# A change to a kernel

A Trainium2 kernel in raw Bass. Each change is traced through the code before it is run; then its result is given, and at the end why.

## The inputs

From the reference program:

~~~python
kernel_name = 'mk_gnn_resnorm_d2_gnn_r32_5ffcd7'
_drawn_inputs = setup_inputs
def setup_inputs(seed: int=0):
    np.random.seed(seed)
    _w = jnp.asarray
    def _rec_inputs():
        import jax
        import jax.numpy as jnp
        _gk = jax.random.key(seed)
        x = -0.000202 + 1 * jax.random.normal(jax.random.fold_in(_gk, 1), (3125, 128), jnp.float32)
        _s = jax.random.randint(jax.random.fold_in(_gk, 2), (50000,), 0, 3125, jnp.int32)
        _d = jax.random.randint(jax.random.fold_in(_gk, 3), (50000,), 0, 3125, jnp.int32)
        _loop = jnp.arange(3125, dtype=jnp.int32)
        src = jnp.concatenate([_s, _d, _loop])
        dst = jnp.concatenate([_d, _s, _loop])
        _o = jnp.argsort(dst, stable=True)
        src = src[_o]
        dst = dst[_o]
        return (x, src, dst)
    x, src, dst = _rec_inputs()
    def _L0_gnn_setup():
        import jax, jax.numpy as jnp
        import numpy as np
        K = 3
        ALPHA = 0.5
        key = jax.random.key(seed)
        k1, k2, k3, k4 = jax.random.split(key, 4)
        N, E, D_IN, D_OUT = (50000, 20000, 128, 128)
        h = jax.random.normal(k1, (N, D_IN), dtype=jnp.float32)
        W = jax.random.normal(k2, (D_OUT, D_IN), dtype=jnp.float32) * (1.0 / np.sqrt(D_IN))
        src = jax.random.randint(k3, (E,), 0, N, dtype=jnp.int64)
        dst = jax.random.randint(k4, (E,), 0, N, dtype=jnp.int64)
        return {'h': h, 'W': W, 'src': src, 'dst': dst}
    _L0_gnn_all = _L0_gnn_setup()
    _L0_gnn_in = {k: v for k, v in _L0_gnn_all.items() if k in ('W',)}
    del _L0_gnn_all
    def _L1_gnn_setup():
        import jax, jax.numpy as jnp
        import numpy as np
        N_NODES = 50000
        N_EDGES = 25000
        H = 128
        LN_EPS = 1e-05
        key = jax.random.key(seed)
        ks = jax.random.split(key, 8)
        x = jax.random.normal(ks[0], (N_NODES, H), dtype=jnp.float32)
        edge_index = jax.random.randint(ks[1], (2, N_EDGES), 0, N_NODES, dtype=jnp.int64)
        W1 = jax.random.normal(ks[2], (2 * H, H), dtype=jnp.float32) * 0.02
        b1 = jnp.zeros((H,), dtype=jnp.float32)
        W2 = jax.random.normal(ks[3], (H, 1), dtype=jnp.float32) * 0.02
        b2 = jnp.zeros((1,), dtype=jnp.float32)
        gamma = jnp.ones((H,), dtype=jnp.float32)
        beta = jnp.zeros((H,), dtype=jnp.float32)
        return {'x': x, 'edge_index': edge_index, 'W1': W1, 'b1': b1, 'W2': W2, 'b2': b2, 'gamma': gamma, 'beta': beta}
    _L1_gnn_all = _L1_gnn_setup()
    _L1_gnn_in = {k: v for k, v in _L1_gnn_all.items() if k in ('W1', 'b1', 'W2', 'b2', 'gamma', 'beta')}
    del _L1_gnn_all
    return {'x': x, 'src': src, 'dst': dst, 'L0_gnn_W': _L0_gnn_in['W'], 'L1_gnn_W1': _L1_gnn_in['W1'], 'L1_gnn_b1': _L1_gnn_in['b1'], 'L1_gnn_W2': _L1_gnn_in['W2'], 'L1_gnn_b2': _L1_gnn_in['b2'], 'L1_gnn_gamma': _L1_gnn_in['gamma'], 'L1_gnn_beta': _L1_gnn_in['beta']}
def setup_inputs(seed=0):
    import zlib
    import numpy as np
    out = dict(_drawn_inputs(seed))
    spreads = {'L1_gnn_b1': (0.0, 0.8), 'L1_gnn_gamma': (1.0, 0.2), 'L1_gnn_beta': (0.0, 0.1)}
    factors = {'L1_gnn_W1': 5.882, 'L1_gnn_W2': 5.657}
    for name, (base, spread) in spreads.items():
        noise = np.random.default_rng([zlib.crc32(name.encode()), seed]).standard_normal(out[name].shape)
        drawn = base * np.exp(spread * noise) if base else spread * noise
        out[name] = jnp.asarray(drawn.astype(out[name].dtype))
    for name, factor in factors.items():
        out[name] = (out[name] * factor).astype(out[name].dtype)
    return out
~~~

## The kernel

This version passes the check below. Parts that the changes do not touch are left out, as marked.

~~~python
import concourse.bass as bass
from concourse import mybir
from contextlib import ExitStack
def gnn_kernel(nc, x, src, dst, w0, w1, b1, w2, b2, gamma, beta, out):
    f32, i32 = mybir.dt.float32, mybir.dt.int32
    f16, f8 = mybir.dt.float16, mybir.dt.float8e4
    ALU, ACT = mybir.AluOpType, mybir.ActivationFunctionType
    ET = mybir.EngineType
    P = 128
    N, D = x.shape
    E = src.shape[0]
    NB = -(-N // P)
    NPAD = NB * P
    JW = 20
    CODES = NB * JW
    TPB = 4
    BPS = 4
    TPS = TPB * BPS
    BE = TPB * P
    SB = -(-E // (TPS * P))
    T = SB * TPS
    NBAT = SB * BPS
    TILES = -(-E // P)
    BATCHES = -(-TILES // TPB)
    TB = -(-T // P)
# ... lines 26 to 32 stand in the diff
    assert D == P and CODES <= 512 and NB % 2 == 1 and SB % 2 == 1 and N + QR <= NPAD and SB >= 9
# ... lines 34 to 42 stand in the diff
        return min(TPB, TILES - b * TPB) if isinstance(b, int) else TPB
    def batches_in(n):
        return min(BPS, BATCHES - n * BPS) if isinstance(n, int) else BPS
    ctx = ExitStack()
    with ctx:
        def sb(name, shape, dt):
            return ctx.enter_context(nc.sbuf_tensor(name, shape, dt))
        def sem(name):
            return ctx.enter_context(nc.semaphore(name))
        bank = [ctx.enter_context(nc.psum_tensor(f"bank{i}", [P, 512], f32)) for i in range(8)]
# ... lines 53 to 55 left out
        hx_words = sb("hx", [P, max(NB * D, 3 * TB * P)], f32)
# ... lines 57 to 59 left out
        UW = 2 * D + 2
        u0_words, u1_words = (sb(f"U{k}", [P, max(NB * UW // 2, 2 * TB * P)], f32) for k in range(2))
        U = [u[:, 0:NB * UW // 2].bitcast(f16).rearrange("p (b k) -> p b k", k=UW)
             for u in (u0_words, u1_words)]
        u8 = mybir.dt.uint8
        region = sb("region", [P, max(NB * NPAD // 4, 2 * TPS * 2 * D + 8192)], f32)
        count = region[:, 0:NB * NPAD // 4].bitcast(f8).rearrange("p (h d) -> p h d", h=NB)
        count_bytes = region[:, 0:NB * NPAD // 4].bitcast(u8).rearrange("p (h d) -> p h d", h=NB)
        def carve(block, taken, sizes, dt=f32):
            words = 1
            for n in sizes:
                words *= n
            view = block[:, taken[0]:taken[0] + words]
            taken[0] += words
            view = view.bitcast(dt) if dt != f32 else view
            if len(sizes) == 1:
                return view
            if len(sizes) == 2:
                return view.rearrange("p (a b) -> p a b", b=sizes[1])
            return view.rearrange("p (a b c) -> p a b c", b=sizes[1], c=sizes[2])
        aggT = sb("aggT", [P, max(NPAD, TB * P)], f32)
        taken = [0]
# ... lines 82 to 90 left out
        taken = [0]
# ... lines 92 to 99 left out
        s_sums = aggT[:, 0:NPAD].rearrange("p (b k) -> p b k", k=D)
        rows = carve(ys_words, [0], [2, TB, P], i32)
        ints = carve(u1_words, [0], [2, TB * P], i32)
        rowf = carve(hx_words, [0], [3, TB * P])
        colf = carve(aggT, [0], [TB * P])
        tbase = carve(u1_words, [0], [T])
# ... lines 106 to 111 stand in the diff
        pass_on = sb("pass_on", [P, NBAT], f16)
        offi = sb("offi", [1, T], i32)
        jT = sb("jT", [P, T], f32)
        idx = sb("idx", [P, T], i32)
        basebc = sb("basebc", [P, NBAT], f32)
        base = {k: sb(f"base{k}", [1, NBAT + 4], i32) for k in (0, 2)}
        rowid = sb("rowid", [P, SB], f32)
        step_f = sb("step_f", [P, NBAT], f32)
# ... lines 120 to 126 stand in the diff
        eps = sb("eps", [P, 1], f32)
        w0s = sb("w0s", [P, D], f32)
        w0T = sb("w0T", [P, D], f32)
        w1s = sb("w1s", [P, 2, D], f32)
        vec = sb("vec", [P, 4, D], f32)
        B1, W2, GAMMA, BETA = range(4)
# ... lines 133 to 141 stand in the diff
        su = sb("su", [P, NB], f32)
        sh = sb("sh", [P, NB], f32)
        indeg = sb("indeg", [P, NB], f32)
        irt = sb("irt", [P, NB], f32)
        nin = sb("nin", [P, NB], f32)
        c1 = sb("c1", [P, NB], f32)
        c3 = sb("c3", [P, NB], f32)
# ... lines 149 to 157 left out
        inow = [sb(f"inow{i}", [P, TPS], i32) for i in range(2)]
        zs = [sb(f"zs{i}", [P, TPB], f32) for i in range(2)]
        ws = [sb(f"ws{i}", [P, TPB], f32) for i in range(2)]
        ohW = [sb(f"ohW{i}", [P, TPB, JW], f32) for i in range(2)]
        fbn = [[sb(f"fbn{r}{i}", [P, GROUP, 6], f32) for i in range(2)] for r in range(2)]
        fmv = [[sb(f"fmv{r}{i}", [P, GROUP, 2], f32) for i in range(2)] for r in range(2)]
# ... lines 164 to 174 stand in the diff
        verdict = sb("verdict", [P, 2], f32)
        verdict_sums = sb("verdict_sums", [P, 2], f32)
# ... lines 177 to 185 left out
        count_zeroed = sem("count_zeroed")
# ... lines 187 to 191 left out
        base_ready = sem("base_ready")
        tbase_ready = sem("tbase_ready")
        low_ready = sem("low_ready")
        code_ready = sem("code_ready")
        high_ready = sem("high_ready")
# ... lines 197 to 203 stand in the diff
        scaled = sem("scaled")
        upper_ready = sem("upper_ready")
# ... lines 206 to 225 left out
        gathered = [sem(f"gathered{i}") for i in range(2 * BPS)]
# ... lines 227 to 267 left out
        def chained(eng, name, before, length):
            done = [0]
            def link(ins=None):
                if ins is None:
                    assert done[0] == length, (name, done[0])
                    return
                done[0] += 1
                ins.then_inc(chain[name], 1)
                eng.wait_ge(chain[name], before + done[0])
            return link
        def load_four(engine, table, n, most, four=BPS):
            _, vals = nc.values_load_multi_w_load_instructions(
                table[0:1, bass.ds(n * four, four)], engines=[engine], min_val=0, max_val=most,
                skip_runtime_bounds_check_because="targets lie in 0..N-1, padding is N, places are clamped")
            return vals
        def in_pairs(eng, body, first, end, peeled=1):
# ... lines 284 to 289 left out
        def over_supers(eng, body):
            body(0)
            with eng.Fori(1, SB - 1, 1) as n:
                body(n)
            body(SB - 1)
        def hold(eng, n):
            if not is_static(n):
                eng.nop(nofuse=True)
        def blk(a, b):
            return a[:, bass.ds(b, 1), :].rearrange("p o k -> p (o k)")
        def is_static(n):
            return isinstance(n, int)
# ... lines 302 to 323 left out
        def _(sp):
            whole, full = E // (P * P), (E % (P * P)) // P
            at = whole * P * P
            sp.wait_ge(pads_set, 2)
            for a, ap in enumerate((src, dst)):
# ... lines 329 to 334 left out
                if E % P:
                    sp.dma_start(rows[full:full + 1, a, whole, 0:E % P],
                                 ap[at + full * P:E].rearrange("(p i) -> p i", p=1)).then_inc(idx_loaded, 16)
# ... lines 338 to 341 left out
            sp.dma_start(xs[0:N - whole * P, whole, :], x[whole * P:N, :]).then_inc(x_loaded, 16)
# ... lines 343 to 349 left out
            def tables(c, p):
                if not (is_static(c) and c >= NB):
                    sp.wait_ge(y_ready, c + 1)
                    hold(sp, c)
                    sp.dma_start(src_table[bass.ds(c * P, P), D:2 * D], blk(ys, c)).then_inc(y_tabled, 16)
# ... lines 355 to 358 left out
                sp.dma_start(src_table[bass.ds((c - 2) * P, P), 0:D], Ps[p][:, :]).then_inc(p_tabled[p], 16)
                sp.wait_ge(q_ready, c - 1)
                hold(sp, c)
                sp.dma_start(tgt_table[bass.ds((c - 2) * P, P), :], Qs[p][:, :]).then_inc(q_tabled[p], 16)
# ... lines 363 to 367 left out
            def window(n, p):
                if not (is_static(n) and n < 2):
                    sp.wait_ge(ohT_ready, n - 1)
                    hold(sp, n)
                    sp.wait_ge(s_psum, (n - 1) * BPS)
                    hold(sp, n)
                first = load_four(ET.SP, base[0], n, N)
# ... lines 375 to 377 left out
                for q in range(batches_in(n)):
                    at = n * (BPS * BE) + q * BE
# ... lines 380 to 398 left out
            with where_needed(sp):
# ... lines 400 to 402 left out
                def general_tables(b):
                    sp.wait_ge(s_rows_ready, b + 1)
                    hold(sp, b)
                    here = bass.ds(b * P, P)
                    sp.dma_start(src_table[here, 0:D], Ps[0][:, :]).then_inc(s_rows_tabled, 16)
                    sp.dma_start(src_table[here, D:2 * D], t1[0][:, :]).then_inc(s_rows_tabled, 16)
                    sp.dma_start(tgt_table[here, :], Qs[0][:, :]).then_inc(s_rows_tabled, 16)
                over_blocks(sp, general_tables)
                def general_store(b):
# ... lines 412 to 414 left out
                    sp.dma_start(out[bass.ds(b * P, size), :], res[0][0:size, 0, :]).then_inc(s_stored, 16)
# ... lines 416 to 418 left out
        def _(g):
            nc.gpsimd.memset(rows[:, 0, E // (P * P):TB, :], NPAD).then_inc(pads_set, 1)
            nc.gpsimd.memset(rows[:, 1, E // (P * P):TB, :], N).then_inc(pads_set, 1)
            nc.gpsimd.memset(xs[:, NB - 1, :], 0.0).then_inc(pads_set, 1)
            nc.gpsimd.memset(ident[:, :], 0.0).then_inc(ident_zero, 1)
            nc.gpsimd.iota(iota[:, :], pattern=[[1, 512]], base=0, channel_multiplier=0,
                           allow_small_or_imprecise_dtypes=True)
# ... lines 426 to 454 stand in the diff
                  .then_inc(hx_ready, 1)
            nc.gpsimd.memset(aggT[:, 0:NPAD], 0.0).then_inc(sums_zeroed, 1)
# ... lines 457 to 459 left out
            def gather(n, p):
                g.wait_ge(inow_ready, n + 1)
                for i in range(tiles_in(n)):
                    q = i // TPB
                    if i % TPB == 0 and not (is_static(n) and n < 2):
                        g.wait_ge(agg_psum, (n - 2) * BPS + q + 1)
                        hold(g, n)
                    nc.gpsimd.indirect_dma_start(
                        out=G[:, p * TPS + i, :], out_offset=None, in_=src_table,
                        in_offset=bass.IndirectOffsetOnAxis(ap=inow[p][:, i:i + 1], axis=0))\
                        .then_inc(gathered[p * BPS + q], 16)
# ... lines 471 to 483 left out
            with where_needed(g):
# ... lines 485 to 487 left out
                for k in (HOP1, HOP2, HOP3, ATTENTION):
# ... lines 489 to 492 left out
                    def general_gather(t):
                        g.wait_ge(s_tile_done, k * TILES + t)
# ... lines 495 to 497 left out
                        g.wait_ge(s_listed, (k - HOP1) * TILES + t + 1)
# ... lines 499 to 504 left out
                        if k == ATTENTION:
                            nc.gpsimd.indirect_dma_start(
                                out=s_targets[:, :], out_offset=None, in_=tgt_table,
                                in_offset=bass.IndirectOffsetOnAxis(ap=s_list[:, 1:2], axis=0))\
                                .then_inc(s_gathered[k - HOP1], 16)
                    over_tiles(g, general_gather)
# ... lines 511 to 517 stand in the diff
            nc.vector.tensor_single_scalar(ints[:, 0, :], r[:, 0, :], 7, ALU.logical_shift_right)
            nc.vector.tensor_copy(rowf[:, 2, :], r[:, 1, :])
            link(nc.vector.tensor_single_scalar(ints[:, 1, :], r[:, 0, :], P - 1, ALU.bitwise_and))
            nc.vector.tensor_copy(rowf[:, 0:2, :], ints[:, :, :]).then_inc(rowf_ready, 1)
            for k in base:
# ... lines 523 to 536 left out
            nc.vector.memset(apart[:, NBAT - 1:NBAT], 1.0)
            link(nc.vector.tensor_tensor(by_batch(offs), by_batch(tbase), base_of, ALU.subtract))
            nc.vector.tensor_tensor(step_f[:, 1:NBAT], basebc[:, 1:NBAT], basebc[:, 0:NBAT - 1], ALU.subtract)
            link(nc.vector.tensor_scalar_min(offs[:, :], offs[:, :], float(OFF_MAX)))
# ... lines 541 to 548 stand in the diff
            dve.wait_ge(base_ready, 1)
            dve.wait_ge(consts_set, 1)
            def one_hot(to, values, width, pairs):
                return nc.vector.tensor_tensor(
                    to, twice[:, 0:width, :].unsqueeze(1).broadcast_to([P, pairs, width, 2]),
                    values.rearrange("p (a t) -> p a t", t=2).unsqueeze(2).broadcast_to([P, pairs, width, 2]),
                    ALU.is_equal)
            def onehots(n):
                for h in range(batches_in(n) // 2):
                    if not (is_static(n) and n == 0):
                        dve.wait_ge(group_done, 2 * n + h - 1)
# ... lines 560 to 567 stand in the diff
                link = chained(dve, "s_set", 1, 10)
                dve.wait_ge(chain["s_set"], 1)
# ... lines 570 to 578 left out
                for k in PASSES:
                    def tile(t):
                        if not (k == 0 and is_static(t) and t == 0):
                            dve.wait_ge(s_tile_done, k * TILES + t)
                        if k == ATTENTION:
# ... lines 584 to 586 left out
                            nc.vector.scalar_tensor_tensor(
                                out=t2[0][:, :], in0=t1[0][:, :], scalar=0.0, in1=vec[:, W2, :], op0=ALU.max,
                                op1=ALU.mult, accum_out=zs[0][:, 0:1]).then_inc(s_score_ready, 1)
# ... lines 590 to 592 left out
                        ends = s_src if k == OUT_DEGREE else s_dst
# ... lines 594 to 596 left out
                    dve.wait_ge(s_tile_done, (k + 1) * TILES)
                    if k in (OUT_DEGREE, IN_DEGREE):
                        into, root, norm = (deg, rt, nout) if k == OUT_DEGREE else (indeg, irt, nin)
# ... lines 600 to 654 left out
            def normalise(link, roots, to):
                link(nc.vector.bn_stats(bns[:, :], v[:, :]))
                hold(dve, roots)
                link(nc.vector.bn_aggr(mv[:, 0:2], bns[:, :]))
                nc.vector.tensor_copy(mv[:, 2:3], mv[:, 1:2]).then_inc(s_root_asked, 1)
                dve.wait_ge(s_root_ready, roots + 1)
# ... lines 661 to 667 stand in the diff
            dve.wait_ge(x_loaded, 32)
            def low_part(g):
                b0, b_end = GROUPS[g]
                dve.wait_ge(upper_ready, g + 1)
                nc.vector.tensor_tensor(U[0][:, b0:b_end, D:2 * D], hx[:, b0:b_end, :], U[0][:, b0:b_end, 0:D],
                                        ALU.subtract).then_inc(u_ready, b_end - b0)
# ... lines 674 to 680 left out
            def scaled_sums(k, b, p, factor, plus, link):
# ... lines 682 to 684 left out
                nc.vector.scalar_tensor_tensor(
                    out=t2[p][:, :], in0=ps[:, 0:D], scalar=factor, in1=t1[p][:, :], op0=ALU.mult,
                    op1=ALU.add).then_inc(hop_drained, 1)
# ... lines 688 to 693 left out
            def hop0(c, p):
                norms, features = not (is_static(c) and c >= NB), not (is_static(c) and c == 0)
                here, last = bass.ds(c, 1), bass.ds(c - 1, 1)
                begin = not features
                link = chained(dve, "hop0", c * 2 + (not begin), 2 + begin)
                if norms:
# ... lines 700 to 702 left out
                    norm = nc.vector.tensor_scalar_max(nin[:, here], irt[:, here], 1.0)
# ... lines 704 to 710 left out
                if norms:
                    hold(dve, c)
                    norm = nc.vector.reciprocal(nin[:, here], nin[:, here])
                if features:
                    u = blk(U[1], c - 1)
# ... lines 716 to 723 stand in the diff
                    feature.then_inc(u_ready, 1)
                    dve.wait_ge(u_ready, NB + c)
                else:
                    link(norm)
# ... lines 728 to 733 left out
            def hop2(c, p):
                drain, norm, product = c, c - 1, c - 3
                if not (is_static(c) and c >= NB):
                    link = chained(dve, "hop2", drain, 1)
# ... lines 738 to 740 left out
                    scaled_sums(2, drain, p, c3[:, bass.ds(drain, 1)], blk(xs, drain), link)
# ... lines 742 to 748 left out
                if normed:
                    link = chained(dve, "norm", norm * 3, 3)
                    dve.wait_ge(v_psum, norm + 1)
# ... lines 752 to 755 left out
                    dve.wait_ge(dev_ready, norm + 1)
                    link(nc.vector.reciprocal(mv[:, 3:4], mv[:, 2:3]))
                    nc.vector.tensor_scalar(blk(ys, norm), v[:, :], mv[:, 0:1], mv[:, 3:4], ALU.subtract,
                                            ALU.mult).then_inc(y_ready, 1)
                    dve.wait_ge(y_ready, norm + 1)
            dve.wait_ge(w_loaded, 16 * 7)
            in_pairs(dve, hop0, 0, NB, 3)
# ... lines 763 to 769 stand in the diff
            for q in range(BPS):
                nc.vector.tensor_scalar(rowid[q * QR:(q + 1) * QR, :], basebc[q * QR:(q + 1) * QR, q:NBAT:BPS],
                                        place[q * QR:(q + 1) * QR, 0:1], float(-q * QR), ALU.add, ALU.add)
# ... lines 773 to 775 left out
            def scores(n, p, q):
# ... lines 777 to 779 left out
                dve.wait_ge(gathered[p * BPS + q], 32 * (n - p) + 16 * m)
                nc.vector.tensor_tensor(
                    S[q % 2][:, 0:m, :], bank[q % 2][:, 0:m * P].rearrange("p (t k) -> p t k", t=m),
                    G[:, p * TPS + q * TPB:p * TPS + q * TPB + m, 0:D], ALU.add).then_inc(s_done, 1)
# ... lines 784 to 790 left out
            def weigh(n, p, q):
# ... lines 792 to 796 left out
                nc.vector.tensor_tensor(
                    ohW[q % 2][:, 0:m, :], ohJ[p][:, q * TPB:q * TPB + m, :],
                    ws[q % 2][:, 0:m].unsqueeze(2).broadcast_to([P, m, JW]), ALU.mult).then_inc(ohw_ready, 1)
            def add_sums(b, q, first_target):
# ... lines 801 to 805 left out
                at = aggT[:, bass.ds(first_target, JW)]
                nc.vector.tensor_tensor(at, bank[2 + q % 2][:, 0:JW], at, ALU.add).then_inc(agg_added, 1)
            def attend(n, p):
                begin = is_static(n) and n == 0
                first = load_four(ET.DVE, base[2], n, N)
                dve.wait_ge(win_loaded[p], 16 * BPS * (n - p) + 32 * batches_in(n))
                if not (is_static(n) and n < 2):
                    dve.wait_ge(s_psum, (n - 1) * BPS)
                nc.vector.tensor_scalar(ohT[p][:, :], dstb[p][:, :], rowid[:, bass.ds(n, 1)], None,
                                        ALU.is_equal).then_inc(ohT_ready, 1)
                if not begin:
                    dve.wait_ge(ohw_ready, n * BPS - 1)
# ... lines 818 to 821 left out
                for q in range(batches_in(n)):
                    scores(n, p, q)
                    if not (begin and q == 0):
                        weigh(*((n, p, q - 1) if q else (n - 1, 1 - p, BPS - 1)))
# ... lines 826 to 832 stand in the diff
                    beyond[:, :].rearrange("p (b t) -> p b t", t=TPB), jT[:, :].rearrange("p (b t) -> p b t", t=TPB),
# ... lines 834 to 839 stand in the diff
                nc.vector.tensor_reduce(excess[:, 6:7], aside[:, :], AX.X, ALU.min, negate=True)
# ... lines 841 to 855 stand in the diff
                link(nc.vector.tensor_reduce(verdict[:, 0:1], excess[:, :], AX.X, ALU.max))
                link(nc.vector.tensor_scalar(verdict[:, 0:1], verdict[:, 0:1], 0.0, None, ALU.is_gt))
                nc.vector.tensor_copy(verdict_sums[:, :], verdict[:, :]).then_inc(verdict_ready, 1)
            def attend_and_more(n, p):
# ... lines 860 to 862 left out
                if is_static(n) and n == 4:
                    dve.wait_ge(verdict_ready, 1)
                    nc.vector.tensor_tensor(y_beta[:, :, :], ys[:, :, :],
# ... lines 866 to 872 stand in the diff
            link(nc.vector.tensor_scalar_min(flag_f[:, 0:1], flag_f[:, 0:1], 1.0))
            nc.vector.tensor_copy(flag[:, :], flag_f[:, 0:1]).then_inc(flag_ready, 1)
            last_firsts = [dve.value_load(base[2][0:1, b + 2:b + 3], min_val=0, max_val=N)
                           for b in (BATCHES - 2, BATCHES - 1)]
# ... lines 877 to 889 left out
            def scales(rnd, g, m):
# ... lines 891 to 894 left out
                nc.vector.scalar_tensor_tensor(
                    out=fms[rnd][g % 2][:, 0:m], in0=fmv[rnd][g % 2][:, 0:m, 0], scalar=-1.0,
                    in1=frs[rnd][g % 2][:, 0:m], op0=ALU.mult, op1=ALU.mult).then_inc(fscale_ready[rnd], 1)
            link = chained(dve, "last", 0, 6 * len(GROUPS))
            sizes = [b_end - b0 for b0, b_end in GROUPS]
            for step in range(len(GROUPS) + 2):
# ... lines 901 to 916 left out
                if 0 <= g < len(GROUPS):
# ... lines 918 to 920 left out
                    link(nc.vector.tensor_tensor(fb[g % 2][:, 0:m, :], fb[g % 2][:, 0:m, :],
                                                 y_beta[:, b0:b_end, :], ALU.add))
                    moments(1, g, fb[g % 2], m)
            link()
            with where_needed(dve):
                general_vector(dve)
        @block.tensor
        def _(pe):
            pe.wait_ge(rowf_ready, 1)
            pe.wait_ge(consts_set, 1)
            def onto_partitions(a):
                for h, (k0, k1) in enumerate(HALVES):
                    for k in range(k0, k1):
                        z = nc.tensor.transpose(bank[2 * a + h][:, (k - k0) * P:(k - k0 + 1) * P],
                                                rowf[:, a, k * P:(k + 1) * P], ident[:, :])
# ... lines 936 to 939 left out
            for h in range(2):
                nc.tensor.matmul(bank[6 + h][:, 0:T // 2], ones[:, :], colf[0:1, h * (T // 2):(h + 1) * (T // 2)],
                                 start=True, stop=True).then_inc(base_psum, 1)
            onto_partitions(1)
            pe.wait_ge(w_loaded, 16 * 7)
# ... lines 945 to 956 stand in the diff
                    pe.wait_ge(pass_ready, 2 * n + h + 1)
                    for c in range(2):
# ... lines 959 to 985 stand in the diff
                if step == 0:
# ... lines 987 to 989 left out
                    nc.tensor.transpose(bank[4][:, 0:P], t2[p][:, :], ident[:, :]).then_inc(x3T_psum, 1)
# ... lines 991 to 996 left out
                elif step == 2:
# ... lines 998 to 1000 left out
                    nc.tensor.transpose(bank[7][:, 0:P], ys[:, b, :], ident[:, :]).then_inc(yT_psum, 1)
# ... lines 1002 to 1009 left out
            def hop(k, b, p):
                begin = is_static(b) and b == 0
# ... lines 1012 to 1017 stand in the diff
                    z = nc.tensor.matmul(bank[2 * (k % 2) + p][:, 0:width],
                                         count[:, h, b * P:(b + 1) * P], U[k % 2][:, h, 0:width],
# ... lines 1020 to 1025 left out
            pe.wait_ge(count_copied, BATCHES)
# ... lines 1027 to 1067 left out
            pe.wait_ge(agg_added, BATCHES)
# ... lines 1069 to 1075 left out
            with where_needed(pe):
                for k in PASSES:
# ... lines 1078 to 1081 left out
                    def general_sums(t):
                        pe.wait_ge(s_hot_ready, k * TILES + t + 1)
# ... lines 1084 to 1112 left out
        def _(act):
# ... lines 1114 to 1124 left out
            for h in range(2):
                act.wait_ge(base_psum, h + 1)
                nc.scalar.copy(tbase[:, h * (T // 2):(h + 1) * (T // 2)], bank[6 + h][:, 0:T // 2])\
                  .then_inc(tbase_ready, 1)
            from_psum(0, 1)
# ... lines 1130 to 1146 stand in the diff
                act.wait_ge(scaled, n + 1)
                nc.scalar.copy(U[0][:, b0:b_end, 0:D], hx[:, b0:b_end, :]).then_inc(upper_ready, 1)
            def first_sums(b, p):
# ... lines 1150 to 1155 left out
                nc.scalar.sqrt(irt[:, bass.ds(b, 1)], bank[p][:, 2 * D:2 * D + 1]).then_inc(inroot_ready, 1)
            in_pairs(act, first_sums, 0, NB, 3)
            def node(c, p):
                if not (is_static(c) and c < 2):
# ... lines 1160 to 1163 left out
                    nc.scalar.copy(yT[:, :], bank[7][:, 0:P]).then_inc(yT_ready, 1)
                if not (is_static(c) and c >= NB):
# ... lines 1166 to 1169 left out
                    nc.scalar.copy(x3T[:, :], bank[4][:, 0:P]).then_inc(x3T_ready, 1)
# ... lines 1171 to 1173 left out
                if not (is_static(c) and c < 2):
# ... lines 1175 to 1177 left out
                    nc.scalar.copy(Ps[p][:, :], bank[6][:, 0:D]).then_inc(p_ready, 1)
# ... lines 1179 to 1181 left out
            def list_sources(n, p):
                nc.scalar.copy(inow[p][:, :], idx[:, bass.ds(n * TPS, TPS)]).then_inc(inow_ready, 1)
# ... lines 1184 to 1186 left out
            def sigmoids(n, p):
                for q in range(batches_in(n)):
# ... lines 1189 to 1195 left out
                    if q == 0 and not (is_static(n) and (n == 0 or n == SB - 1)):
                        for r in range(BPS):
                            act.wait_ge(gathered[(1 - p) * BPS + r], 32 * (n + p))
# ... lines 1199 to 1265 left out
~~~

## The check

Each version is built for the chip and then run in the instruction-level simulator with its race detector on. The run must end, and the outputs must be finite and agree with the reference within bounds. A version can fail by a data race, a semaphore race, a deadlock, NaN or inf, wrong values, a read of memory that it has not written, or a refusal by the build. The simulator fills memory that was never written with NaN and refuses most reads of bytes that still belong to an earlier tile.

## Change 1, to the kernel above

~~~diff
--- before.py
+++ after.py
@@ -26,7 +26,7 @@
     QR = P // BPS
     LN_EPS = 1e-5
     USCALE = 32.0
-    ROUND_UP = 1.0308
+    UNIT = 512.0
     DEGREE_LIMIT = 63.0
     X_MAX, X_MIN = 16.0, 1.0 / 16
     GROUP = 4
@@ -34,9 +34,10 @@
     TW = 7
     GT = 2 * TPB
     OFF_MAX = JW - TW
-    AWAY = 64.0
+    KW = 4
+    AWAY = 128.0
     MW = NB * TW
-    assert TPS == 2 * GT and NB * TW + TW <= 2048 and 2 * NB <= AWAY and BATCHES % BPS == 2
+    assert TPS == 2 * GT and NB * TW + TW <= 2048 and NB * KW <= AWAY and BATCHES % BPS == 2
     def tiles_in(n):
         return min(TPS, TILES - n * TPS) if isinstance(n, int) else TPS
     def tiles_of(b):
@@ -106,6 +107,7 @@
         offs = carve(u1_words, [T], [T])
         apart = carve(u1_words, [3 * T], [NBAT])
         within = carve(u1_words, [2 * T], [T])
+        scaled_high = carve(u1_words, [3 * T + NBAT], [NBAT])
         code = sb("code", [P, T], f16)
         low = sb("low", [P, T], f16)
         high = sb("high", [P, T], f16)
@@ -120,7 +122,6 @@
         one = sb("one", [P, 1], f32)
         iota = sb("iota", [P, 512], f16)
         twice = sb("twice", [P, MW, 2], f16)
-        zeros = sb("zeros", [P, P], f16)
         ident = sb("ident", [P, P], f32)
         ones = sb("ones", [1, P], f32)
         place = sb("place", [P, 1], f32)
@@ -133,9 +134,9 @@
         b2s = sb("b2s", [P, 1], f32)
         M = [sb(f"M{i}", [P, GT // 2, MW, 2], f16) for i in range(2)]
         L = [sb(f"L{i}", [P, GT // 2, P, 2], f16) for i in range(2)]
-        H = [sb(f"H{i}", [P, GT // 2, NB, 2], f16) for i in range(2)]
-        K = [sb(f"K{i}", [P, NB, 2], f16) for i in range(2)]
-        stage = [sb(f"stage{i}", [P, NB, JW], f8) for i in range(BPS)]
+        H = [sb(f"H{i}", [P, GT // 2, P, 2], f16) for i in range(2)]
+        K = [sb(f"K{i}", [P, NB * KW, 2], f16) for i in range(2)]
+        outsum = sb("outsum", [P, P], f32)
         deg = sb("deg", [P, NB], f32)
         rt = sb("rt", [P, NB], f32)
         nout = sb("nout", [P, NB], f32)
@@ -164,11 +165,12 @@
         fsd = [[sb(f"fsd{r}{i}", [P, GROUP], f32) for i in range(2)] for r in range(2)]
         frs = [[sb(f"frs{r}{i}", [P, GROUP], f32) for i in range(2)] for r in range(2)]
         fms = [[sb(f"fms{r}{i}", [P, GROUP], f32) for i in range(2)] for r in range(2)]
-        excess = sb("excess", [P, 7], f32)
+        excess = sb("excess", [P, 11], f32)
         taken = [0]
         widest = carve(hx_words, taken, [NBAT])
         beyond = carve(hx_words, taken, [T])
         aside = carve(hx_words, taken, [T])
+        apart_by = carve(hx_words, taken, [T])
         y_beta = hx
         idxf = carve(hx_words, [0], [T])
         largest = sb("largest", [P, NB], f32)
@@ -197,7 +199,10 @@
         pass_ready = sem("pass_ready")
         group_done = sem("group_done")
         batch_done = sem("batch_done")
-        staged = sem("staged")
+        upper_zeroed = sem("upper_zeroed")
+        outsum_ready = sem("outsum_ready")
+        outsum_turned = sem("outsum_turned")
+        pads_cleared = sem("pads_cleared")
         count_copied = sem("count_copied")
         outdeg_ready = sem("outdeg_ready")
         outroot_ready = sem("outroot_ready")
@@ -426,29 +431,19 @@
             nc.gpsimd.memset(ones[:, :], 1.0)
             nc.gpsimd.memset(eps[:, :], LN_EPS)
             nc.gpsimd.memset(one[:, :], 1.0)
-            nc.gpsimd.memset(zeros[:, :], 0.0)
             nc.gpsimd.iota(twice[:, :, :], pattern=[[1, MW], [0, 2]], base=0, channel_multiplier=0,
                            allow_small_or_imprecise_dtypes=True)
             nc.gpsimd.iota(place[:, :], pattern=[[0, 1]], base=0, channel_multiplier=1,
                            allow_small_or_imprecise_dtypes=True)
-            nc.gpsimd.memset(U[0][:, :, 2 * D:2 * D + 2], 1.0)
+            nc.gpsimd.memset(U[0][:, :, 2 * D:2 * D + 2], UNIT)
             g.wait_ge(ident_zero, 1)
             nc.gpsimd.affine_select(out=ident[:, :], in_=ident[:, :], compare_op=ALU.not_equal, fill=1.0,
                                     base=0, pattern=[[-1, P]], channel_multiplier=1).then_inc(consts_set, 1)
             nc.gpsimd.memset(region[:, ZEROED:NB * NPAD // 4], 0.0).then_inc(count_zeroed, 1)
-            g.wait_ge(base_ready, 1)
-            g.wait_ge(count_zeroed, 2)
-            def windows(n):
-                first = load_four(ET.Pool, base[0], n, N)
-                for q in range(batches_in(n)):
-                    b = n * BPS + q
-                    g.wait_ge(staged, b + 1)
-                    if not (is_static(b) and b == 0):
-                        g.wait_ge(count_copied, b)
-                    hold(g, n)
-                    nc.gpsimd.tensor_copy(count_bytes[:, :, bass.ds(first[q], JW)],
-                                          stage[q][:, :, :].bitcast(u8)).then_inc(count_copied, 1)
-            over_supers(g, windows)
+            for h in range(2):
+                nc.gpsimd.memset(H[h][:, :, NB:P, :], 0.0).then_inc(upper_zeroed, 1)
+            g.wait_ge(count_copied, BATCHES)
+            nc.gpsimd.memset(count_bytes[:, :, N:NPAD], 0).then_inc(pads_cleared, 1)
             for b0, b_end in GROUPS:
                 g.wait_ge(u_ready, b_end)
                 nc.gpsimd.tensor_scalar(hx[:, b0:b_end, :], hx[:, b0:b_end, :], 0.5, None, ALU.mult)\
@@ -511,7 +506,7 @@
         @block.vector
         def _(dve):
             nc.vector.memset(region[:, 0:ZEROED], 0.0).then_inc(count_zeroed, 1)
-            link = chained(dve, "prep", 0, 8)
+            link = chained(dve, "prep", 0, 9)
             dve.wait_ge(pads_set, 2)
             dve.wait_ge(idx_loaded, 16 * 2 * (bool(E // (P * P)) + bool((E % (P * P)) // P) + bool(E % P)))
             r = rows[:, :, :, :].rearrange("p a b i -> p a (b i)")
@@ -541,8 +536,9 @@
             nc.vector.tensor_copy(offi[0:1, :], offs[0:1, :])
             link(nc.vector.tensor_tensor(within[:, :], jT[:, :], offs[:, :], ALU.subtract))
             dve.wait_ge(colf_ready, 3 * len(HALVES))
+            link(nc.vector.tensor_scalar(scaled_high[:, :], high[:, TPB - 1:T:TPB], float(KW), None, ALU.mult))
             nc.vector.scalar_tensor_tensor(
-                out=pass_on[:, :], in0=apart[:, :], scalar=AWAY, in1=high[:, TPB - 1:T:TPB], op0=ALU.mult, op1=ALU.add)
+                out=pass_on[:, :], in0=apart[:, :], scalar=AWAY, in1=scaled_high[:, :], op0=ALU.mult, op1=ALU.add)
             nc.vector.scalar_tensor_tensor(
                 out=code[:, :], in0=high[:, :], scalar=float(TW), in1=within[:, :], op0=ALU.mult, op1=ALU.add)\
                 .then_inc(base_ready, 1)
@@ -560,8 +556,8 @@
                     here = bass.ds(n * TPS + h * GT, GT)
                     one_hot(L[h][:, :, :, :], low[:, here], P, GT // 2).then_inc(low_ready, 1)
                     one_hot(M[h][:, :, :, :], code[:, here], MW, GT // 2).then_inc(code_ready, 1)
-                    one_hot(H[h][:, :, :, :], high[:, here], NB, GT // 2).then_inc(high_ready, 1)
-                    one_hot(K[h][:, :, :].unsqueeze(1), pass_on[:, bass.ds(n * BPS + 2 * h, 2)], NB, 1)\
+                    one_hot(H[h][:, :, 0:NB, :], high[:, here], NB, GT // 2).then_inc(high_ready, 1)
+                    one_hot(K[h][:, :, :].unsqueeze(1), pass_on[:, bass.ds(n * BPS + 2 * h, 2)], NB * KW, 1)\
                         .then_inc(pass_ready, 1)
             over_supers(dve, onehots)
             def general_vector(dve):
@@ -661,7 +657,9 @@
                 link(nc.vector.reciprocal(mv[:, 3:4], mv[:, 2:3]))
                 return nc.vector.tensor_scalar(to, v[:, :], mv[:, 0:1], mv[:, 3:4], ALU.subtract, ALU.mult)
             dve.wait_ge(batch_done, BATCHES)
-            nc.vector.tensor_scalar_max(deg[:, :], bank[4][:, 0:NB], 1.0).then_inc(outdeg_ready, 1)
+            nc.vector.tensor_copy(outsum[:, :], bank[4][:, 0:P]).then_inc(outsum_ready, 1)
+            dve.wait_ge(outsum_turned, 1)
+            nc.vector.tensor_scalar_max(deg[:, :], bank[5][:, 0:NB], 1.0).then_inc(outdeg_ready, 1)
             dve.wait_ge(outroot_ready, 1)
             link(nc.vector.reciprocal(nout[:, :], rt[:, :]))
             link(nc.vector.tensor_scalar(su[:, :], nout[:, :], USCALE, None, ALU.mult))
@@ -716,8 +714,8 @@
                     feature = nc.vector.tensor_copy(u[:, 0:D], t2[1 - p][:, :])
                 link(feature if features else norm)
                 if norms:
-                    nc.vector.tensor_scalar(c3[:, here], nin[:, here], 1.0 / USCALE, None, ALU.mult)
-                    norm = nc.vector.scalar_tensor_tensor(out=c1[:, here], in0=nin[:, here], scalar=0.5,
+                    nc.vector.tensor_scalar(c3[:, here], nin[:, here], UNIT / USCALE, None, ALU.mult)
+                    norm = nc.vector.scalar_tensor_tensor(out=c1[:, here], in0=nin[:, here], scalar=0.5 * UNIT,
                                                           in1=nout[:, here], op0=ALU.mult, op1=ALU.mult)
                 if features:
                     feature = nc.vector.tensor_tensor(u[:, D:2 * D], t2[1 - p][:, :], u[:, 0:D], ALU.subtract)
@@ -763,7 +761,7 @@
             hop0(NB, NB % 2)
             in_pairs(dve, hop1, 0, NB)
             dve.wait_ge(u_ready, 3 * NB)
-            link = chained(dve, "prep", 8, 1)
+            link = chained(dve, "prep", 9, 1)
             link(nc.vector.scalar_tensor_tensor(
                 out=idxf[:, :], in0=high[:, :], scalar=float(P), in1=low[:, :], op0=ALU.mult, op1=ALU.add))
             nc.vector.tensor_scalar_min(idx[:, :], idxf[:, :], float(NPAD - 1)).then_inc(idx_ready, 1)
@@ -826,7 +824,7 @@
                     if not (begin and q < 2):
                         add_sums(n * BPS + q - 2, q, first[q])
             def judge_input():
-                link = chained(dve, "verdict", 0, 9)
+                link = chained(dve, "verdict", 0, 11)
                 nc.vector.memset(widest[:, NBAT - 1:NBAT], float(JW - 1))
                 link(nc.vector.tensor_scalar_min(widest[:, 0:NBAT - 1], step_f[:, 1:NBAT], float(JW - 1)))
                 link(nc.vector.tensor_tensor(
@@ -834,6 +832,13 @@
                     widest[:, :].unsqueeze(2).broadcast_to([P, NBAT, TPB]), ALU.subtract))
                 AX = mybir.AxisListType
                 nc.vector.tensor_reduce(excess[:, 0:1], beyond[:, :], AX.X, ALU.max)
+                nc.vector.memset(excess[:, 8:9], 0.0)
+                nc.vector.memset(excess[:, 10:11], 0.0)
+                link(nc.vector.tensor_tensor(apart_by[:, 0:T - 1], jT[:, 1:T], jT[:, 0:T - 1], ALU.subtract))
+                ends = apart_by[:, TPB - 1:T - 1:TPB]
+                link(nc.vector.tensor_tensor(ends, ends, step_f[:, 1:NBAT], ALU.add))
+                nc.vector.tensor_reduce(excess[:, 7:8], apart_by[:, 0:TILES - 1], AX.X, ALU.min, negate=True)
+                nc.vector.tensor_reduce(excess[0:1, 8:9], apart_by[0:1, 0:TILES], AX.X, ALU.max)
                 link(nc.vector.scalar_tensor_tensor(
                     out=aside[:, :], in0=high[:, :], scalar=-float(TW), in1=code[:, :], op0=ALU.mult, op1=ALU.add))
                 nc.vector.tensor_reduce(excess[:, 5:6], aside[:, :], AX.X, ALU.max)
@@ -841,15 +846,20 @@
                 nc.vector.tensor_reduce(excess[:, 1:2], jT[:, :], AX.X, ALU.min, negate=True)
                 nc.vector.tensor_reduce(excess[:, 2:3], indeg[:, :], AX.X, ALU.max)
                 nc.vector.tensor_reduce(verdict[:, 1:2], indeg[:, :], AX.X, ALU.add)
+                left = N - (NB - 1) * P
+                nc.vector.tensor_reduce(excess[:, 9:10], indeg[:, 0:NB - 1], AX.X, ALU.min, negate=True)
+                nc.vector.tensor_scalar(excess[0:left, 10:11], indeg[0:left, NB - 1:NB], -1.0, 1.0, ALU.mult, ALU.add)
                 nc.vector.memset(largest[:, NB - 1:NB], 1.0)
                 link(nc.vector.tensor_reduce(largest[:, 0:NB - 1], xs[:, 0:NB - 1, :], AX.X, ALU.max,
                                              apply_absolute_value=True))
-                left = N - (NB - 1) * P
                 link(nc.vector.tensor_reduce(largest[0:left, NB - 1:NB], xs[0:left, NB - 1, :], AX.X, ALU.max,
                                              apply_absolute_value=True))
                 nc.vector.tensor_reduce(excess[:, 3:4], largest[:, :], AX.X, ALU.max)
                 link(nc.vector.tensor_reduce(excess[:, 4:5], largest[:, :], AX.X, ALU.min, negate=True))
                 nc.vector.tensor_scalar(excess[:, 5:6], excess[:, 5:6], float(TW - 1), None, ALU.subtract)
+                nc.vector.tensor_scalar(excess[0:1, 8:9], excess[0:1, 8:9], float(TW), None, ALU.subtract)
+                nc.vector.tensor_scalar(excess[:, 7:8], excess[:, 7:8], 1.0, None, ALU.add)
+                nc.vector.tensor_scalar(excess[:, 9:10], excess[:, 9:10], 1.0, None, ALU.add)
                 nc.vector.tensor_scalar(excess[:, 2:3], excess[:, 2:3], DEGREE_LIMIT, None, ALU.subtract)
                 nc.vector.tensor_scalar(excess[:, 3:4], excess[:, 3:4], X_MAX, None, ALU.subtract)
                 link(nc.vector.tensor_scalar(excess[:, 4:5], excess[:, 4:5], X_MIN, None, ALU.add))
@@ -866,7 +876,7 @@
                                             vec[:, BETA:BETA + 1, :].broadcast_to([P, NB, D]), ALU.add)
             in_pairs(dve, attend_and_more, 0, SB - 2, 5)
             dve.wait_ge(verdict_psum, 1)
-            link = chained(dve, "verdict", 9, 3)
+            link = chained(dve, "verdict", 11, 3)
             nc.vector.tensor_copy(flag_f[:, 0:1], bank[7][0:1, 0:1])
             link(nc.vector.tensor_scalar(flag_f[:, 1:2], bank[7][0:1, 1:2], float(E), None, ALU.not_equal))
             link(nc.vector.tensor_tensor(flag_f[:, 0:1], flag_f[:, 0:1], flag_f[:, 1:2], ALU.add))
@@ -945,12 +955,11 @@
             pe.wait_ge(colf_ready, 3 * len(HALVES))
             nc.tensor.transpose(bank[5][:, 0:P], w0s[:, :], ident[:, :]).then_inc(w0T_psum, 1)
             pe.wait_ge(base_ready, 1)
-            def clear(q):
-                nc.tensor.matmul(bank[q][:, 0:CODES], zeros[:, :], iota[:, 0:CODES], start=True, stop=False)
-            clear(0)
+            pe.wait_ge(upper_zeroed, 2)
             def counts(n):
                 begin, final = is_static(n) and n == 0, is_static(n) and n == SB - 1
                 for h in range(batches_in(n) // 2):
+                    at = [load_four(ET.PE, offi, n * BPS + 2 * h + c, OFF_MAX, TPB) for c in range(2)]
                     pe.wait_ge(low_ready, 2 * n + h + 1)
                     pe.wait_ge(code_ready, 2 * n + h + 1)
                     pe.wait_ge(high_ready, 2 * n + h + 1)
@@ -959,27 +968,28 @@
                         q = 2 * h + c
                         b = n * BPS + q
                         end = final and q == batches_in(n) - 1
-                        at = load_four(ET.PE, offi, b, OFF_MAX, TPB)
                         window = bank[q][:, 0:CODES].rearrange("p (h j) -> p h j", j=JW)
                         for i in range(TPB):
                             a, t = divmod(c * TPB + i, 2)
-                            nc.tensor.matmul(window[:, :, bass.ds(at[i], TW)], L[h][:, a, :, t], M[h][:, a, :, t],
-                                             start=False, stop=i == TPB - 1)
-                            z = nc.tensor.matmul(bank[4][:, 0:NB], L[h][:, a, :, t], H[h][:, a, :, t],
+                            nc.tensor.matmul(window[:, :, bass.ds(at[c][i], TW)], L[h][:, a, :, t], M[h][:, a, :, t],
+                                             start=begin and q == 0 and i == 0, stop=i == TPB - 1,
+                                             skip_group_check=True)
+                            z = nc.tensor.matmul(bank[4][:, 0:P], H[h][:, a, :, t], L[h][:, a, :, t],
                                                  start=begin and q == 0 and i == 0, stop=end and i == TPB - 1)
                         z.then_inc(batch_done, 1)
                         if end:
                             continue
                         q = (q + 1) % BPS
                         if not (begin and b < BPS - 1):
-                            pe.wait_ge(staged, b - BPS + 2)
-                        clear(q)
+                            pe.wait_ge(count_copied, b - BPS + 2)
                         window = bank[q][:, 0:CODES].rearrange("p (h j) -> p h j", j=JW)
-                        z = nc.tensor.matmul(window[:, :, 0:1], L[h][:, GT // 4 * (c + 1) - 1, :, 1], K[h][:, :, c],
-                                             start=False, stop=False)
+                        z = nc.tensor.matmul(window[:, :, 0:KW], L[h][:, GT // 4 * (c + 1) - 1, :, 1], K[h][:, :, c],
+                                             start=True, stop=False, skip_group_check=True)
                         if c == 1:
                             z.then_inc(group_done, 1)
             over_supers(pe, counts)
+            pe.wait_ge(outsum_ready, 1)
+            nc.tensor.transpose(bank[5][:, 0:P], outsum[:, :], ident[:, :]).then_inc(outsum_turned, 1)
             SLOTS = ((NB // 12, 2, 3), (2 * NB // 5, 0, 1), (3 * NB // 4, 3, 3), (NB - 2, 1, 1))
             def node_step(step, b):
                 p = b % 2
@@ -1012,6 +1022,8 @@
                 width = 2 * D + 1 if k == 0 else 2 * D
                 if b >= 2:
                     pe.wait_ge(hop_drained, k * NB + b - 1)
+                if k == 0 and b == NB - 1:
+                    pe.wait_ge(pads_cleared, 1)
                 for h in range(NB):
                     if begin:
                         pe.wait_ge(u_ready, k * NB + h + 1)
@@ -1130,17 +1142,18 @@
             from_psum(1, 2)
             act.wait_ge(w0T_psum, 1)
             nc.scalar.mul(w0T[:, :], bank[5][:, 0:D], 0.5)
-            def to_stage(n):
+            act.wait_ge(count_zeroed, 2)
+            def to_count(n):
+                first = load_four(ET.Activation, base[0], n, N)
                 for q in range(batches_in(n)):
                     b = n * BPS + q
                     act.wait_ge(batch_done, b + 1)
-                    if not (is_static(n) and n == 0):
-                        act.wait_ge(count_copied, b - BPS + 1)
-                    hold(act, n)
-                    nc.scalar.activation(stage[q][:, :, :],
-                                         bank[q][:, 0:CODES].rearrange("p (h j) -> p h j", j=JW),
-                                         ACT.Copy, scale=ROUND_UP, saturate=True).then_inc(staged, 1)
-            over_supers(act, to_stage)
+                    if not (is_static(b) and b == 0):
+                        act.wait_ge(count_copied, b)
+                    nc.scalar.copy(count_bytes[:, :, bass.ds(first[q], JW)],
+                                   bank[q][:, 0:CODES].rearrange("p (h j) -> p h j", j=JW)).then_inc(count_copied, 1)
+            act.wait_ge(base_ready, 1)
+            over_supers(act, to_count)
             act.wait_ge(outdeg_ready, 1)
             nc.scalar.sqrt(rt[:, :], deg[:, :]).then_inc(outroot_ready, 1)
             for n, (b0, b_end) in enumerate(GROUPS):
~~~

### Trace

1. Hunks in order.
- Constants: ROUND_UP out; UNIT=512, KW=4, AWAY=128 in.
- `scaled_high` is carved in u1_words; `zeros` and `stage` go.
- H widens to P columns and K to NB*KW; `outsum` is new; `excess` has 11 columns; `apart_by` is carved in hx.
- Semaphores: `staged` out; upper_zeroed, outsum_ready, outsum_turned, pads_cleared in.
- Pool: the window copies go; memsets of H's upper part and of the pads come.
- DVE: prep chain 9, K scaled by KW, out-degree through `outsum`, c1 and c3 times UNIT, more verdict terms.
- PE: `clear` goes, the carry matmul opens banks 1 and later, bank 4 is turned, hop waits for the pads.
- ACT: copies the banks straight into count_bytes.

2. Numbers. N=3125, NB=25, NPAD=3200, E=103125, SB=51, T=816, NBAT=204, TILES=806, BATCHES=202, TB=7, CODES=500. The asserts hold: 25*4=100<=128 and 202%4=2.

3. Is a raw byte a right count? Byte n read as fp8e4 is n/512 for n below 16 (subnormals, then the first binade). `UNIT` in U[0]'s last columns restores the degree, and c1 and c3 carry 512. Multiplicities of 16 or more are not expected with 50000 random pairs. The scale closes.

4. scaled_high sits at words 3*816+204=2652 to 2856 of u1_words, which has 25*258/2=3225. Its chain link lifts prep from 8 to 9, and the later `chained(dve, "prep", 9, 1)` agrees. pass_on is high*4, or at least 128 when apart is 1, so it misses twice[0:100]. How `apart` is formed is left out.

5. Out-degree. H[h] is now stationary with 128 columns; DVE writes 0:25, Pool writes 25:128, and PE has `pe.wait_ge(upper_zeroed, 2)`. The result is [high, low]; DVE copies it, PE transposes it into bank 5, DVE reads 0:25. outsum_ready follows batch_done 202, and PE waits for it only after all counts, so there is no cycle. Bank 5's older reader is ACT's w0T mul, ahead of every count_copied increment in ACT's strict FIFO, as the Trainium skill describes that queue. PE has waited on late count_copied values by then.

6. Copy ordering. On ACT, b=0 waits batch_done 1 and count_zeroed 2; b=1 waits count_copied 1; b=201 waits 201. Overlapping column writes are serial. On PE after b=3 the next bank is 0, last used by batch 0, and the wait is count_copied >= 3-4+2 = 1. A middle b=100 opens bank 1, last used by batch 97, and waits 98. For b=0..2 no wait is needed beyond colf_ready, which releases the transposes. ACT's register loads from base[0] follow `act.wait_ge(base_ready, 1)`.

7. Pads. Pool waits count_copied 202, clears 3125:3200, and the hop with b == 24 waits pads_cleared. b is a Python number there, since `if b >= 2` tests it. Pool then serves the GROUPS loop, whose u_ready needs nothing from Pool after that point. No deadlock.

8. Verdict. apart_by ends: columns 3..811 step 4 give 203, matching step_f[:, 1:204]. Columns 7 to 10 of excess are all written before the closing reduce. Two extra links make 11, and the later chain starts at 11. Degree below 64 makes the lane difference at least 1, the mean degree of 33 puts successive tiles about 4 targets apart against TW=7, and every node has a self loop, so no new term should become positive on this input.

9. What now defines columns that no tile covers? The removed `clear(q)` wrote all 500 columns of each bank. Now bank 0 begins with `start=begin and q == 0 and i == 0` on 7 columns per block h, and the others with `window[:, :, 0:KW]`, `start=True`. By the Trainium skill's PSUM page, first_mm clears the bits of the bank and not its data. Uncovered columns hold whatever was there.

10. Does the final value survive such columns? Tile offsets run forward from 0 with gaps under 7, and the next batch begins at its first target, which is at most one past the last target covered. So stale columns of window b lie at or after base[b+1] and later windows rewrite them; the last window's tail lies past N and is cleared. Final counts are finite and right.

11. But ACT reads all of `bank[q][:, 0:CODES]` on the first use too. Were those columns ever written? Mean degree is 33, so batch 1 (edges 512 to 1023) has its fourth tile starting about 384/33 = 11 or 12 targets in. It covers to column 17 or 18, leaving j=19 of every h untouched unless the offset reaches 13. The same goes for batch 3.

12. Earlier writers of banks 0 to 3 are the transposes `bank[2 * a + h][:, (k - k0) * P:...]`. With TB=7 row groups and at most four per 512-column bank, one bank of each pair gets at most 384 columns if HALVES splits the seven without overlap; the definition is left out. With 4 and 3, banks 1 and 3 keep 384..511 unwritten.

13. j=19 of h=20 is column 419, and of h=24 column 499. In batch 1 neither the carry (j 0..3) nor the tiles (up to j about 18) write them, and nothing printed wrote them before. The copy of batch 1 therefore reads PSUM never written, filled with NaN. Its destination is uint8, so the NaN would not travel as such and a later window would rewrite the byte; but the read itself remains, and the check names it.

14. Weighing. Ordering, scale, coverage and verdict close. What stands is the read of unwritten columns in bank 1 at the second copy, near certain for this input under a 4/3 split. The remaining doubt is whether a read whose bytes are later overwritten is reported, and the unseen HALVES. The forecast is failure at that read; had it passed, the riskiest access would be the same copy, saved by the overlap of windows.

Verdict before the run: it reads memory that it has not written, or goes out of bounds (chance of passing: 45 in 100).

### Result

The version read memory that it had not written, or went out of bounds.

~~~text
RuntimeError: Attempt to read data for psum tensor bank1 (id: 2) accessed memory that's partially uninitialized
~~~

## Trying a fix

Steps 11 to 13 found this fault. The message's bank1 is the bank of batch 1: its opening covers `window[:, :, 0:KW]`, its tiles miss late j, while `to_count` reads all 500 columns. Every bank needs one full write before its first opening, which later starts leave in place as data.

~~~diff
--- before.py
+++ after.py
@@ -957,4 +957,8 @@
             pe.wait_ge(base_ready, 1)
             pe.wait_ge(upper_zeroed, 2)
+            for q in range(BPS):
+                nc.tensor.matmul(bank[q][:, :].rearrange("p (a k) -> p a k", k=P), iota[:, 0:P],
+                                 H[0][:, :, NB:NB + P // 2, :].rearrange("p a k t -> p a (k t)"),
+                                 start=True, stop=True)
             def counts(n):
                 begin, final = is_static(n) and n == 0, is_static(n) and n == SB - 1
~~~

Four products with Pool's zeroed part of `H[0]` fill all 512 columns of banks 0 to 3 with zeros, after `colf_ready` and `upper_zeroed`. No tensor or semaphore is added, and 25 + 64 = 89 stays inside 128. The new risks are the merged view of the moving operand and PE reading beside DVE's writes to 0:25, on disjoint bytes. A hidden fault in the byte copy, its registers or the verdict weighs more. Chance of passing: 76 in 100.

The patched version passed the check.

The patched version passed; it was not run on a chip. The patch makes the refused read a read of written bytes without an added wait: four products at the start, not one per batch as `clear(q)` had. By the printed code the final counts are the same with and without it, so it answers the check and not a wrong value. Bank 0 passed its first copy before the patch, and under the assumed 4/3 split the transposes fill banks 0 and 2, so products for banks 1 and 3 likely suffice; `HALVES` is left out, so this is not settled.

## Why change 1 failed

The deciding rule is the check's: a copy out of PSUM may not read unwritten bytes, even where later windows rewrite the copied bytes. Before the change, `clear(q)` protected these lines: its matmul with `start=True` wrote all 500 columns of a bank before each batch.

On a chip, the PSUM page says data persists and `first_mm` clears bits only, so the read returns leftovers. Columns after the last covered target lie in later windows, which rewrite them, and the end is cleared by Pool. The printed code thus points to a checker objection only (chip not run).

The trace in hindsight. The forecast was right. Steps 11 to 13 decided it. Recount: 384/33 is 11.6, 20*20+19 is 419, 24*20+19 is 499. Step 12 rested on the left-out `HALVES`, assumed to split 4 and 3; the message fits that. Step 4 left the forming of `apart` open. The result settles step 14's doubt: such a read is reported although later windows rewrite its bytes. No second fault was named; the patched version passed with the carry, copies and pads as they were.

To carry over. When a change removes a matmul that wrote a whole PSUM bank, count which columns the remaining writes, transposes included, cover before the first whole-bank read, since `first_mm` clears bits and not data. A later overwrite of the copied bytes does not excuse that read in this check.
